# A change to a kernel

A Trainium2 kernel in raw Bass. Each change is traced through the code before it is run; then its result is given, and at the end why.

## The inputs

From the reference program:

~~~python
kernel_name = 'mk_vit_tower_cls_d1_tok_img768_r4_fd944c'
~~~

The reference program's inputs, by name, type and shape:

~~~text
x: float32 [16, 3, 96, 96]
cls_tok: float32 [1, 1, 192]
L0_tok_W: float32 [192, 3, 16, 16]
L0_tok_b: float32 [192]
L0_attn_W_q: float32 [192, 192]
L0_attn_W_k: float32 [192, 192]
L0_attn_W_v: float32 [192, 192]
L0_attn_W_o: float32 [192, 192]
L0_ffn_Wg: float32 [192, 8]
L0_ffn_bg: float32 [8]
L0_ffn_W1: float32 [8, 192, 768]
L0_ffn_b1: float32 [8, 768]
L0_ffn_W2: float32 [8, 768, 192]
L0_ffn_b2: float32 [8, 192]
~~~

## The kernel

This version passes the check below. Parts that the changes do not touch are left out, as marked.

~~~python
import concourse.bass as bass
from concourse import mybir
from contextlib import ExitStack, nullcontext
F32 = mybir.dt.float32
BF16 = mybir.dt.bfloat16
FP16 = mybir.dt.float16
F32R = mybir.dt.float32r
I32 = mybir.dt.int32
U32 = mybir.dt.uint32
ALU = mybir.AluOpType
ACT = mybir.ActivationFunctionType
AX = mybir.AxisListType
IMAGES = 16
SEQ = 37
GROUP = 3
TOK = GROUP * SEQ
N = IMAGES * SEQ
TILES = -(-N // TOK)
ROWS = [min(TOK, N - t * TOK) for t in range(TILES)]
D = 192
DA, DB = 128, D - 128
HEADS, HD = 12, 16
LH = 3
LD = LH * HD
HALF = 2 * LD
QUADS = HEADS // LH
UNITS = QUADS * GROUP
KC = 6
E = 8
F = 768
FC = F // 128
EPS = 1e-5
BLK = 128
CAP = -(-N // BLK) * BLK
MAXB = CAP // BLK
SPARE = E * CAP
NB = (2 * N - E) // BLK + E
MINB = -(-2 * N // BLK)
C_TOK, C_IDX, C_GATE, PAY = 256, 257, 259, 261
PAYS = 4
A_HI, A_LO, B_HI, B_LO, W2_HL = 0, F, 2 * F, 3 * F, 4 * F
WCOLS = 4 * F + FC * 2 * D
EARLY = 6
LG, RK = 2 * TOK, 2 * TOK + D
PC = LD + 1
BLOCK_WARM_UP = 18
WPARTS = 3
FH = F // 2
NB2 = NB + NB % 2
T_EXP, T_ROW, T_TURN, T_LIVE, T_END, T_COLS = 0, NB, 2 * NB, 3 * NB, 3 * NB + 1, 3 * NB + 3
FIRST_PARTS = {"ident": ((128, 128), F32), "image": ((TOK, GROUP), F32)}
REST_PARTS = {
# ... lines 53 to 59 left out
def part_words(shape, dt):
    n = mybir.dt.size(dt)
    for d in shape[1:]:
        n *= d
    return -(-n // 32) * 8
def words(parts):
    return sum(part_words(shape, dt) for shape, dt in parts.values())
class Region:
    def __init__(self, nc, at, end):
        self.nc, self.at, self.end = nc, at, end
    def __call__(self, name, shape, dt=F32):
        size = mybir.dt.size(dt)
        for n in shape[1:]:
            size *= n
        t = self.nc.alloc_sbuf_tensor_at(name, shape, dt, offset=self.at)
        self.at += -(-size // 32) * 32
        assert self.at <= self.end, (name, self.at, self.end)
        return t
def vit_block(nc, patches, w_tok, tok_rows, w_qkv, rope, packed_first, packed_rest, w1_a, w1_bb, w1_b, b1, w2,
              pad_rows, out):
    xs = nc.dram_tensor("dispatched", (SPARE + BLK, PAY), F32, kind="Internal").ap()
    ctx = ExitStack()
    with ctx:
        def sem(name):
            return ctx.enter_context(nc.semaphore(name))
        bank = [ctx.enter_context(nc.psum_tensor(f"bank{i}", [128, 512], F32)) for i in range(8)]
        slab = ctx.enter_context(nc.sbuf_tensor("slab", [128, (nc.sbuf_bytes_remaining - 64) // 4], F32))
# ... lines 87 to 91 left out
        def part(pack, parts, name):
            at = 0
            for other, (shape, dt) in parts.items():
                w = part_words(shape, dt)
                if other == name:
                    n = 1
                    for d in shape[1:]:
                        n *= d
                    flat = pack[0:shape[0], at:at + n * mybir.dt.size(dt) // 4]
                    return flat if dt == F32 else flat.bitcast(dt)
                at += w
# ... lines 103 to 109 left out
        b1lo_sb = keep("b1lo_sb", [E, F], F32R)
# ... lines 111 to 119 left out
        hn2t = keep("hn2t", [HALF + 1, 2, 2, TOK])
# ... lines 121 to 126 left out
        b1raw_sb = Region(nc, pay_at, keep.at)("b1raw_sb", [E, F])
# ... lines 128 to 135 left out
        b2hi_sb = keep("b2hi_sb", [128, D], F32R)
# ... lines 137 to 148 left out
        b1hi_sb = Region(nc, spent_at, after_spent)("b1hi_sb", [E, F], F32R)
        w_at = keep.at
        we = Region(nc, w_at, top)("we", [128, E, WCOLS], F32R)
# ... lines 152 to 200 left out
        ld_rest = sem("ld_rest")
# ... lines 202 to 219 left out
        p_ready = sem("p_ready")
        pt_done = sem("pt_done")
        pt_copied = sem("pt_copied")
# ... lines 223 to 235 left out
        scattered = [sem(f"scattered{b}") for b in range(PAYS)]
        out_first = sem("out_first")
        count_done = sem("count_done")
        table_ready = sem("table_ready")
        padded = sem("padded")
        w1_hi = sem("w1_hi")
        w2_hi = sem("w2_hi")
        w_raw = [sem(f"w_raw{e}") for e in range(E)]
        b1_raw = sem("b1_raw")
        b1_lo = sem("b1_lo")
        b1_rows = sem("b1_rows")
        lo_dve = sem("lo_dve")
        lo_pool = sem("lo_pool")
        early_free = sem("early_free")
        xin_ld = [sem(f"xin_ld{b}") for b in range(2)]
        xt_done = sem("xt_done")
        xhi_ready = sem("xhi_ready")
# ... lines 253 to 266 left out
        def blocks_in_use(engine):
            engine.wait_ge(table_ready, 1)
            live = engine.value_load(tablei[0:1, T_LIVE:T_LIVE + 1], min_val=MINB, max_val=NB)
            return lambda b: engine.If(live > b) if b >= MINB else nullcontext()
        block = ctx.enter_context(nc.Block())
        @block.sync
        def _(sp):
# ... lines 274 to 281 left out
            sp.dma_start(wqkv_sb[:, :, :], w_qkv).then_inc(ld_attn, 16)
            sp.dma_start(rope_sb[:, :, :], rope).then_inc(ld_rope, 16)
            sp.dma_start(rest_pack[:, :], packed_rest).then_inc(ld_rest, 16)
            sp.dma_start(b1raw_sb[:, :], b1).then_inc(b1_raw, 16)
            def load_raw(e):
                sp.dma_start(raw[e][:, A_LO:A_LO + F], w1_a[:, e, :]).then_inc(w_raw[e], 16)
                sp.dma_start(raw[e][0:DB, B_LO:B_LO + F], w1_b[:, e, :]).then_inc(w_raw[e], 16)
                sp.dma_start(raw[e][:, B_HI:B_HI + F], w1_bb[:, e, :]).then_inc(w_raw[e], 16)
                sp.dma_start(raw[e][:, W2_HL:WCOLS].rearrange("p (f c) -> p f c", c=2 * D)[:, :, D:2 * D],
                             w2[:, e, :, :]).then_inc(w_raw[e], 16)
            for e in range(EARLY):
                load_raw(e)
            for s in range(2):
                rows = xs.rearrange("(a p) c -> p a c", p=BLK)[:, s::2, :]
                sp.dma_start(rows, pad_rows[:, s:s + 1, :].to_broadcast([BLK, rows.shape[1], PAY])).then_inc(padded, 16)
            def store_h(t):
                n = ROWS[t]
                sp.wait_ge(h2_ready, t + 1)
                sp.dma_start(out[t * TOK:t * TOK + n, :], h[0:n, t, :]).then_inc(out_first, 16)
# ... lines 301 to 307 left out
            def load_block(b):
                row = sp.value_load(tablei[0:1, T_ROW + b:T_ROW + b + 1], min_val=0, max_val=SPARE)
                if b >= 2:
                    sp.wait_ge(xt_done, b - 1)
                    sp.wait_ge(gate_ready, b - 1)
                sp.dma_start(xin[:, b % 2, :], xs[bass.ds(row, BLK), :]).then_inc(xin_ld[b % 2], 16)
            for b in range(PAYS):
                sp.wait_ge(scattered[b], 32 * len(range(b, TILES, PAYS)))
            sp.wait_ge(table_ready, 1)
            load_block(0)
# ... lines 318 to 323 left out
        def _(pool):
            def root(t, rnd):
                n = ROWS[t]
                pool.wait_ge(veps_ready, rnd * TILES + t + 1)
                nc.gpsimd.tensor_tensor(rstd[0:n, t:t + 1], veps[0:n, t:t + 1], nhalf[0:n, :], ALU.pow)\
                    .then_inc(rstd_ready, 1)
            def split_w2(e):
                pool.wait_ge(w2_hi, e + 1)
                hl = we[:, e, W2_HL:WCOLS].rearrange("p (f c) -> p f c", c=2 * D)
                whole = raw[e][:, W2_HL:WCOLS].rearrange("p (f c) -> p f c", c=2 * D)
                nc.gpsimd.tensor_tensor(hl[:, :, D:2 * D], whole[:, :, D:2 * D], hl[:, :, 0:D], ALU.subtract)\
                    .then_inc(lo_pool, 1)
            def split_w1(e):
                pool.wait_ge(w1_hi, e + 1)
                nc.gpsimd.tensor_tensor(we[:, e, A_LO:A_LO + F], raw[e][:, A_LO:A_LO + F], we[:, e, A_HI:A_HI + F],
                                        ALU.subtract)
                nc.gpsimd.tensor_tensor(we[0:DB, e, B_LO:B_LO + F], raw[e][0:DB, B_LO:B_LO + F],
                                        we[0:DB, e, B_HI:B_HI + F], ALU.subtract).then_inc(lo_pool, 1)
            def bias_rows(e0, e1):
                if e1 > EARLY:
                    pool.wait_ge(early_free, 1)
                pool.dma_start(we[DB:DB + 1, e0:e1, B_LO:B_LO + F], b1[e0:e1, :]).then_inc(b1_rows, 16)
                pool.dma_start(we[DB + 1:DB + 2, e0:e1, B_LO:B_LO + F], b1lo_sb[e0:e1, :]).then_inc(b1_rows, 16)
            def dispatch(t):
                n = ROWS[t]
                pool.wait_ge(row_ready, t + 1)
                if t == 0:
                    pool.wait_ge(padded, 32)
                for j in range(2):
                    pool.indirect_dma_start(xs, bass.IndirectOffsetOnAxis(ap=rowu[0:n, t, j:j + 1], axis=0),
                                            pay[0:n, t % PAYS, :], None).then_inc(scattered[t % PAYS], 16)
            for s in range(2):
                pool.dma_start(out[N + s * BLK:N + s * BLK + BLK, :], pad_rows[:, s, 0:D]).then_inc(added[s], 16)
            pool.wait_ge(fixed, 1)
            for t in range(TILES):
                root(t, 0)
            pool.wait_ge(ld_const, 16)
            nc.gpsimd.tensor_copy(vp[:, :, :, :, LD].rearrange("p t q i -> p (t q) i"),
                                  image_sb[:, :].unsqueeze(1).to_broadcast([TOK, TILES * QUADS, GROUP]))\
                .then_inc(ones_ready, 1)
            for t in range(TILES):
                n = ROWS[t]
                pool.wait_ge(rope_ready, t + 1)
                nc.gpsimd.tensor_tensor(qk[0:n, t, :], ropec[0:n, t % 2, :], ropes[0:n, t % 2, :], ALU.add)\
                    .then_inc(qk_ready, 1)
            pool.wait_ge(b1_lo, 1)
            bias_rows(0, EARLY)
            for t in range(2):
                split_w1(t + 1)
                root(t, 1)
            root(2, 1)
            dispatch(0)
# ... lines 376 to 386 left out
            for e in range(EARLY - 1, E - 1):
                split_w2(e)
            pool.wait_ge(out_first, 16 * TILES)
            used = blocks_in_use(pool)
            pool.wait_ge(turns_ready, 1)
            ends_at = [pool.value_load(tablei[0:1, T_END + s:T_END + s + 1], min_val=16 * (MINB // 2),
                                       max_val=8 * NB2 + 16) for s in range(2)]
            for b in range(NB):
                with used(b):
                    if b >= 1:
                        turn = pool.value_load(tablei[0:1, T_TURN + b:T_TURN + b + 1], min_val=16, max_val=8 * NB2 + 16)
                    pool.wait_ge(y_ready, b + 1)
                    pool.wait_ge(gate_ready, b + 1)
                    if b >= 1:
                        pool.wait_ge(added[(b - 1) % 2], turn)
                    pool.indirect_dma_start(out, bass.IndirectOffsetOnAxis(ap=tokblk[:, b:b + 1], axis=0),
                                            y[:, b % 2, :], None, compute_op=ALU.add).then_inc(added[b % 2], 16)
            for s in range(2):
                pool.wait_ge(added[s], ends_at[s])
        @block.tensor
        def _(pe):
# ... lines 408 to 419 left out
            def normal_t(t):
                n = ROWS[t]
                bk = bank[4 + t % 2]
                pe.wait_ge(hn_ready, t + 1)
                pe.wait_ge(h_copied, min(TILES, 5 + t))
                if t >= 2:
                    pe.wait_ge(hnt_copied, t - 1)
                tr(bk[0:HALF, 0:n], hn[0:n, t, 0:HALF], ident_sb[0:n, 0:n])
                tr(bk[0:HALF, TOK:TOK + n], hn[0:n, t, HALF:D], ident_sb[0:n, 0:n]).then_inc(hnt_done, 1)
            def project(t):
                n, b = ROWS[t], t % 2
                pe.wait_ge(hnt_copied, t + 1)
                if t >= 2:
                    pe.wait_ge(rope_ready, t - 1)
                for f in range(2):
                    last = mm(bank[6 + b][0:n, 0:2 * D], hnt[:, b, f, 0:n], wqkv_sb[:, f, 0:2 * D], start=(f == 0),
                              stop=(f == 1))
                last.then_inc(qk_done, 1)
                if t >= 2:
                    pe.wait_ge(v_ready, t - 1)
                for f in range(2):
                    last = mm(bank[2 + b][0:n, 0:D], hnt[:, b, f, 0:n], wqkv_sb[:, f, 2 * D:3 * D], start=(f == 0),
                              stop=(f == 1))
                last.then_inc(v_done, 1)
            pe.wait_ge(ld_const, 16)
            normal_t(0)
            pe.wait_ge(ld_attn, 16)
            for t in range(TILES - 1):
                normal_t(t + 1)
                project(t)
            def qk_t(t):
                n = ROWS[t]
                pe.wait_ge(qk_ready, t + 1)
                if t == 0:
                    pe.wait_ge(rope_ready, TILES - 1)
                else:
                    pe.wait_ge(qs_ready, t)
                    pe.wait_ge(ks_ready, t)
                for c in range(4):
                    at = TOK * (c % 2)
                    last = tr(bank[(6, 1)[c // 2]][0:HALF, at:at + n], qk[0:n, t, HALF * c:HALF * c + HALF],
                              ident_sb[0:n, 0:n])
                last.then_inc(qkt_done, 1)
# ... lines 463 to 476 left out
                        c = slice(SEQ * i, SEQ * i + SEQ)
                        last = mm(o[:, :, c], qs[:, f, i, :, :].rearrange("p l k -> p (l k)"), ks[:, :, f, c], start=False,
                                  stop=(f == 1 and i == ni - 1))
                last.then_inc(s_done, 1)
            def probs_t(t):
                n = ROWS[t]
                pe.wait_ge(p_ready, t + 1)
                if t >= 1:
                    pe.wait_ge(pt_copied, t)
                else:
                    pe.wait_ge(v_ready, TILES - 1)
                for q in range(QUADS):
                    last = tr(bank[2][0:n, TOK * q:TOK * q + TOK], probs[:, q, 0:n], ident_sb[0:TOK, 0:TOK])
                last.then_inc(pt_done, 1)
            def values(t):
                n = ROWS[t]
                ni = n // SEQ
                pe.wait_ge(pt_copied, t + 1)
                if t == 0:
                    pe.wait_ge(ones_ready, 1)
                    pe.wait_ge(v_ready, TILES)
                    pe.wait_ge(hnt_copied, TILES)
                else:
                    pe.wait_ge(am_ready, 2 * t)
                for q in range(QUADS):
                    o = bank[3 + q // 2][0:TOK, 0:2 * GROUP * PC].rearrange("p (i g c) -> p i g c", g=2, c=PC)
                    last = mm(o[:, 0:ni, q % 2, :], pt[0:n, q, :], vp[0:n, t, q, 0:ni, :], start=True, stop=True)
                    if q % 2 == 1:
                        last.then_inc(pv_done, 1)
            def attended_t(t):
                ni = ROWS[t] // SEQ
                if t >= 1:
                    pe.wait_ge(h2_ready, t)
                else:
                    pe.wait_ge(rope_ready, TILES)
                if t >= 3:
                    pe.wait_ge(row_ready, t - 2)
                for f in range(2):
                    pe.wait_ge(am_ready, 2 * t + f + 1)
                    for i in range(ni):
                        c = f * TOK + SEQ * i
                        last = mm(bank[7][0:HALF, c:c + SEQ], am[:, f, i, :, :].rearrange("p g d -> p (g d)"), pick_sb[:, :],
                                  start=True, stop=True)
                last.then_inc(aot_done, 1)
            def out_project(t):
                n, b = ROWS[t], t % 2
                pe.wait_ge(aot_copied, t + 1)
                for f in range(2):
                    last = mm(bank[7][0:n, 2 * TOK:2 * TOK + D], aot[:, b, f, 0:n], wo_sb[:, f, :], start=(f == 0),
                              stop=(f == 1))
                last.then_inc(wo_done, 1)
            def gates_t(t):
                n = ROWS[t]
                pe.wait_ge(hn_ready, TILES + t + 1)
                if t >= 1:
                    pe.wait_ge(chosen_ready, t)
                tr(bank[5][0:HALF, 0:n], pay[0:n, t % PAYS, 0:HALF], ident_sb[0:n, 0:n])
                tr(bank[5][0:HALF, TOK:TOK + n], pay[0:n, t % PAYS, HALF:D], ident_sb[0:n, 0:n])\
                    .then_inc(hnt_done, 1)
            def logits(t):
                n, b = ROWS[t], t % 2
                pe.wait_ge(hnt_copied, TILES + t + 1)
                o = bank[5][0:n, LG:LG + E]
                mm(o, hn2t[0:HALF, b, 0, 0:n], wg_sb[0:HALF, 0, :], start=True, stop=False)
                mm(o, hn2t[:, b, 1, 0:n], wg_sb[:, 1, :], start=False, stop=True).then_inc(lg_done, 1)
            def ranks(t):
                n = ROWS[t]
                pe.wait_ge(chosen_ready, t + 1)
                pe.wait_ge(h2_ready, min(TILES, t + 3))
                if t >= 1:
                    pe.wait_ge(row_ready, t)
                o = bank[7][0:n, RK:RK + E]
                last = mm(o, before_sb[0:n, 0:n], member[0:n, t, :], start=True, stop=(t == 0))
                for u in range(t):
                    last = mm(o, onesh_sb[0:ROWS[u], 0:n], member[0:ROWS[u], u, :], start=False, stop=(u == t - 1))
                last.then_inc(rank_done, 1)
            pe.wait_ge(ld_rest, 16)
            qk_t(0)
            project(TILES - 1)
            for i in range(TILES + 1):
                if i < TILES:
                    scores(i)
                if i >= 1:
                    attended_t(i - 1)
                if i >= 2:
                    gates_t(i - 2)
                if i + 1 < TILES:
                    qk_t(i + 1)
                if i >= 1:
                    out_project(i - 1)
                if i >= 2:
                    logits(i - 2)
                if i < TILES:
                    probs_t(i)
                if i >= 3:
                    ranks(i - 3)
                if i < TILES:
                    values(i)
            ranks(TILES - 2)
            gates_t(TILES - 1)
            logits(TILES - 1)
            ranks(TILES - 1)
            for t in range(TILES):
                last = mm(bank[0][:, 0:E], onesh_sb[0:ROWS[t], :], member[0:ROWS[t], t, :],
                          start=(t == 0), stop=(t == TILES - 1))
            last.then_inc(count_done, 1)
            pe.wait_ge(table_ready, 1)
            def block_t(b):
                pe.wait_ge(xin_ld[b % 2], 16 * (b // 2 + 1))
                if b >= 1:
                    pe.wait_ge(xlo_ready, b)
                tr(bank[0][:, 0:BLK], xin[:, b % 2, 0:DA], ident_sb[:, :])
                tr(bank[0][:, BLK:2 * BLK], xin[:, b % 2, DA:2 * DA], ident_sb[:, :]).then_inc(xt_done, 1)
            def layer1(b, expert):
                pe.wait_ge(xlo_ready, b + 1)
                for hf in range(2):
                    if b >= 1:
                        pe.wait_ge(gelu_done, 2 * b - 1 + hf)
                    parts = ((xahi, A_HI), (xalo, A_HI), (xahi, A_LO), (xb1, B_HI), (xb2, B_LO))
                    for i, (x, c) in enumerate(parts):
                        rows = x.shape[0]
                        w = we[0:rows, bass.ds(expert, 1), c + hf * FH:c + hf * FH + FH].rearrange("p e c -> p (e c)")
                        last = mm(bank[1 + hf][:, 0:FH], x[:, :], w, start=(i == 0), stop=(i == 4))
                    last.then_inc(l1_done, 1)
            def hidden_t(b):
                for q, (f0, f1) in enumerate(((0, 4), (4, FC))):
                    pe.wait_ge(gelu_done, 2 * b + 2)
                    if b >= 1:
                        pe.wait_ge(htlo_ready, 2 * b - 1 + q)
                    for f in range(f0, f1):
                        last = tr(bank[3 + q][:, (f - f0) * 128:(f - f0) * 128 + 128], hid[:, f * 128:f * 128 + 128],
                                  ident_sb[:, :])
                    last.then_inc(ht_done, 1)
            def layer2(b, expert):
# ... lines 611 to 619 left out
                    w = we[:, bass.ds(expert, 1), c:c + D].rearrange("p e c -> p (e c)")
                    mm(o[:, 0:D], htlo[:, f, :], w, start=False, stop=False)
                pe.wait_ge(gate_ready, b + 1)
                mm(o[:, 0:D], taken[:, b % 3, :], b2hl_sb[:, :], start=False, stop=True).then_inc(l2_done, 1)
            def expert_of(b):
                return pe.value_load(tablei[0:1, T_EXP + b:T_EXP + b + 1], min_val=0, max_val=E - 1)
            pe.wait_ge(w1_hi, 1)
            for _ in range(BLOCK_WARM_UP):
                mm(bank[3][:, 0:FH], we[:, 0, A_HI:A_HI + 128], we[:, 0, A_HI:A_HI + FH], start=True, stop=True)
            pe.wait_ge(early_free, 1)
            block_t(0)
            pe.wait_ge(lo_dve, 10)
            pe.wait_ge(lo_pool, 6)
            pe.wait_ge(b1_rows, 64)
            pe.wait_ge(b2_split, 1)
            expert = expert_of(0)
            layer1(0, expert)
            block_t(1)
# ... lines 638 to 651 left out
        def _(act):
            fn = nc.scalar.activation
            def normal_copy(t):
                n = ROWS[t]
                act.wait_ge(hnt_done, t + 1)
                if t >= 2:
                    act.wait_ge(v_done, t - 1)
                fn(hnt[:, t % 2, :, 0:n],
                   bank[4 + t % 2][0:HALF, 0:2 * TOK].rearrange("p (f s) -> p f s", s=TOK)[:, :, 0:n], ACT.Copy)\
                    .then_inc(hnt_copied, 1)
            def v_parts(t):
                n = ROWS[t]
                act.wait_ge(v_done, t + 1)
                for i in range(n // SEQ):
                    last = fn(vp[0:n, t, :, i, 0:LD], bank[2 + t % 2][0:n, 0:D].rearrange("p (q d) -> p q d", d=LD),
                              ACT.Copy, scale=image_sb[0:n, i:i + 1])
                last.then_inc(v_ready, 1)
            def round_w1(e):
                act.wait_ge(w_raw[e], 64)
                fn(we[:, e, A_HI:A_HI + F], raw[e][:, A_LO:A_LO + F], ACT.Copy)
                fn(we[:, e, B_HI:B_HI + F], raw[e][:, B_HI:B_HI + F], ACT.Copy).then_inc(w1_hi, 1)
            def round_w2(e):
                act.wait_ge(w_raw[e], 64)
                hl = we[:, e, W2_HL:WCOLS].rearrange("p (f c) -> p f c", c=2 * D)
                whole = raw[e][:, W2_HL:WCOLS].rearrange("p (f c) -> p f c", c=2 * D)
                fn(hl[:, :, 0:D], whole[:, :, D:2 * D], ACT.Copy).then_inc(w2_hi, 1)
            act.wait_ge(fixed, 1)
            fn(preload[:, :], nhalf[:, :], ACT.Exp)
            act.wait_ge(embed_done, TILES)
            act.wait_ge(ld_const, 16)
            normal_copy(0)
            for t in range(TILES - 1):
                normal_copy(t + 1)
                v_parts(t)
                if t == 3:
                    round_w1(0)
            def copy_k(t):
                n = ROWS[t]
                act.wait_ge(qkt_done, t + 1)
                if t >= 1:
                    act.wait_ge(s_done, t)
                else:
                    act.wait_ge(ld_rest, 16)
                k = bank[1][0:HALF, 0:2 * TOK].rearrange("p (f s) -> p f s", s=TOK)[:, :, 0:n]
                for g in range(2):
                    last = fn(ks[:, g, :, 0:n], k, ACT.Copy, scale=quadmask_sb[:, g:g + 1])
                last.then_inc(ks_ready, 1)
            def exps(t):
                n = ROWS[t]
                act.wait_ge(less_ready, t + 1)
                fn(probs[:, :, 0:n], probs[:, :, 0:n], ACT.Exp).then_inc(p_ready, 1)
            def turned(t):
                n = ROWS[t]
                act.wait_ge(pt_done, t + 1)
                if t >= 1:
                    act.wait_ge(pv_done, 2 * t)
                fn(pt[0:n, :, :], bank[2][0:n, 0:4 * TOK].rearrange("p (q s) -> p q s", s=TOK), ACT.Copy)\
                    .then_inc(pt_copied, 1)
            def copy_attended(t):
                n, b = ROWS[t], t % 2
                act.wait_ge(aot_done, t + 1)
                if t >= 2:
                    act.wait_ge(wo_done, t - 1)
                fn(aot[:, b, :, 0:n], bank[7][0:HALF, 0:2 * TOK].rearrange("p (f s) -> p f s", s=TOK)[:, :, 0:n],
                   ACT.Copy).then_inc(aot_copied, 1)
            def copy_second(t):
                n, b = ROWS[t], t % 2
                act.wait_ge(hnt_done, TILES + t + 1)
                if t >= 2:
                    act.wait_ge(lg_done, t - 1)
                fn(hn2t[0:HALF, b, :, 0:n],
                   bank[5][0:HALF, 0:2 * TOK].rearrange("p (f s) -> p f s", s=TOK)[:, :, 0:n], ACT.Copy)\
                    .then_inc(hnt_copied, 1)
            def gate_exp(t):
                n = ROWS[t]
                act.wait_ge(gneg_ready, t + 1)
                fn(gexp[0:n, t, :], gmax[0:n, t, :], ACT.Exp, bias=gneg[0:n, t:t + 1],
                   accum_out=gsum[0:n, t:t + 1]).then_inc(gexp_ready, 1)
            copy_k(0)
            v_parts(TILES - 1)
            round_w2(0)
            for i in range(TILES + 2):
                if 1 <= i <= TILES:
                    copy_attended(i - 1)
                if i >= 2:
                    copy_second(i - 2)
                if i < TILES:
# ... lines 739 to 751 left out
            def tokens_high(b):
                act.wait_ge(xt_done, b + 1)
                if b >= 1:
                    act.wait_ge(l1_done, 2 * b)
                fn(xahi[:, :], bank[0][:, 0:BLK], ACT.Copy)
                fn(xb1[:, :], bank[0][:, BLK:2 * BLK], ACT.Copy)
                fn(xb2[0:DB, :], bank[0][0:DB, BLK:2 * BLK], ACT.Copy).then_inc(xhi_ready, 1)
            def gelu(b, halves=(0, 1)):
                for hf in halves:
                    act.wait_ge(l1_done, 2 * b + hf + 1)
                    if b >= 1:
                        act.wait_ge(ht_done, 2 * b)
                    else:
                        act.wait_ge(table_ready, 1)
                    fn(hid[:, hf * FH:hf * FH + FH], bank[1 + hf][:, 0:FH], ACT.Gelu).then_inc(gelu_done, 1)
            def hidden_high(b):
                for q, (f0, f1) in enumerate(((0, 4), (4, FC))):
                    act.wait_ge(ht_done, 2 * b + q + 1)
                    if b >= 1:
                        act.wait_ge(l2_done, b)
                    fn(hthi[:, f0:f1, :], bank[3 + q][:, 0:(f1 - f0) * 128].rearrange("p (f s) -> p f s", s=128),
                       ACT.Copy).then_inc(hthi_ready, 1)
            def output_cross(b):
                act.wait_ge(l2_done, b + 1)
                act.wait_ge(gate_ready, b + 1)
                if b >= 1:
                    act.wait_ge(y_ready, b)
                fn(y1[:, :], bank[6 + b % 2][:, D:2 * D], ACT.Copy, scale=gblk[:, b:b + 1]).then_inc(y1_ready, 1)
            fn(preload[:, :], nhalf[:, :], ACT.Gelu)
            tokens_high(0)
# ... lines 782 to 796 left out
        def _(dve):
            v = nc.vector
            steps = [0]
            def step(ins):
                steps[0] += 1
                ins.then_inc(dve_step, 1)
                dve.wait_ge(dve_step, steps[0])
            def norm_stats(t):
                n = ROWS[t]
                step(v.bn_stats(stats[0:n, t, :], h[0:n, t, :]))
                step(v.bn_aggr(mv[0:n, t, :], stats[0:n, t, :]))
                v.tensor_scalar(veps[0:n, t:t + 1], mv[0:n, t, 1:2], EPS, None, ALU.add).then_inc(veps_ready, 1)
            def norm_apply(t, rnd):
# ... lines 810 to 816 left out
                if t >= PAYS:
                    dve.wait_ge(scattered[t % PAYS], 32 * (t // PAYS))
                v.tensor_scalar(pay[0:n, t % PAYS, 0:D], h[0:n, t, :], mv[0:n, t, 0:1], rstd[0:n, c], ALU.subtract,
                                ALU.mult)
                v.tensor_copy(pay[0:n, t % PAYS, C_TOK:C_TOK + 1].bitcast(U32), tokids_sb[0:n, t:t + 1])
                v.tensor_scalar(pay[0:n, t % PAYS, D:D + DB], h[0:n, t, DA:D], mv[0:n, t, 0:1], rstd[0:n, c],
                                ALU.subtract, ALU.mult).then_inc(hn_ready, 1)
            v.memset(nhalf[:, :], -0.5).then_inc(fixed, 1)
            def split_w1(e):
                dve.wait_ge(w1_hi, e + 1)
                v.tensor_tensor(we[:, e, A_LO:A_LO + F], raw[e][:, A_LO:A_LO + F], we[:, e, A_HI:A_HI + F],
                                ALU.subtract)
                v.tensor_tensor(we[0:DB, e, B_LO:B_LO + F], raw[e][0:DB, B_LO:B_LO + F],
                                we[0:DB, e, B_HI:B_HI + F], ALU.subtract).then_inc(lo_dve, 1)
            for t in range(TILES + 1):
                if t < TILES:
                    n = ROWS[t]
                    if t == 0:
                        dve.wait_ge(ld_embed, 16)
                    dve.wait_ge(embed_done, t + 1)
                    v.tensor_tensor(h[0:n, t, :], bank[t][0:n, 0:D], tokrows_sb[0:n, :], ALU.add).then_inc(h_copied, 1)
# ... lines 838 to 841 left out
            def split_w2(e):
                dve.wait_ge(w2_hi, e + 1)
                hl = we[:, e, W2_HL:WCOLS].rearrange("p (f c) -> p f c", c=2 * D)
                whole = raw[e][:, W2_HL:WCOLS].rearrange("p (f c) -> p f c", c=2 * D)
                v.tensor_tensor(hl[:, :, D:2 * D], whole[:, :, D:2 * D], hl[:, :, 0:D], ALU.subtract)\
                    .then_inc(lo_dve, 1)
            def split_biases():
                dve.wait_ge(ld_rest, 16)
                step(v.tensor_copy(b2hi_sb[:, :], b2_sb[:, :]))
                v.scalar_tensor_tensor(out=b2hl_sb[:, :], in0=b2hi_sb[:, :].bitcast(F32), scalar=expertids_sb[:, 0:1],
                                       in1=b2_sb[:, :], op0=ALU.mult, op1=ALU.add).then_inc(b2_split, 1)
                dve.wait_ge(b1_raw, 16)
                step(v.tensor_copy(b1hi_sb[:, :], b1raw_sb[:, :]))
                step(v.tensor_tensor(b1lo_sb[:, :], b1raw_sb[:, :], b1hi_sb[:, :], ALU.subtract))
                v.memset(hn2t[HALF:HALF + 1, :, 1, :], 1.0).then_inc(b1_lo, 1)
            def rope(t):
                n, b = ROWS[t], t % 2
                dve.wait_ge(qk_done, t + 1)
                if t >= 2:
                    dve.wait_ge(qk_ready, t - 1)
                x = bank[6 + b][0:n, 0:2 * D].rearrange("p (a c) -> p a c", a=2)
                v.tensor_tensor(ropec[0:n, b, :].rearrange("p (a c) -> p a c", a=2), x,
                                rope_sb[0:n, 0, :].unsqueeze(1).to_broadcast([n, 2, D]), ALU.mult)
                x = bank[6 + b][0:n, 0:2 * D].rearrange("p (c s) -> p c s", s=2)
                turned = ropes[0:n, b, :].rearrange("p (c s) -> p c s", s=2)
                sn = rope_sb[0:n, 1, :].rearrange("p (c s) -> p c s", s=2)
                for a in range(2):
                    for s in range(2):
                        cs = slice(a * D // 2, (a + 1) * D // 2)
                        last = v.tensor_tensor(turned[:, cs, s], x[:, cs, 1 - s], sn[:, :, s], ALU.mult)
                last.then_inc(rope_ready, 1)
            def spread_q(t):
                n = ROWS[t]
                dve.wait_ge(qkt_done, t + 1)
                if t >= 1:
                    dve.wait_ge(s_done, t)
                m = 2 * n // SEQ
                if n == TOK:
                    q = bank[6][0:HALF, 0:2 * TOK].rearrange("p (u s) -> p u s", s=SEQ)
                    o = qs[:, :, :, :, :].rearrange("p f i l s -> p (f i) l s")
                else:
                    q = bank[6][0:HALF, 0:2 * TOK].rearrange("p (f s) -> p f s", s=TOK)[:, :, 0:SEQ]
                    o = qs[:, :, 0, :, :]
                v.tensor_tensor(o, q.unsqueeze(2).to_broadcast([HALF, m, LH, SEQ]),
                                headmask_sb[:, :].unsqueeze(1).unsqueeze(3).to_broadcast([HALF, m, LH, SEQ]), ALU.mult)\
                    .then_inc(qs_ready, 1)
            def less_max(t):
                n = ROWS[t]
                ni = n // SEQ
                u = QUADS * ni
                dve.wait_ge(s_done, t + 1)
                if t >= 1:
                    dve.wait_ge(pt_done, t)
                s = bank[0][0:TOK, 0:4 * TOK]
                p = probs[:, :, :].rearrange("p q c -> p (q c)")
                if ni == GROUP:
                    s, p = (a.rearrange("p (u k) -> p u k", k=SEQ) for a in (s, p))
                else:
                    s, p = (a.rearrange("p (q c) -> p q c", c=TOK)[:, :, 0:SEQ] for a in (s, p))
                step(v.tensor_reduce(smax[:, 0:u], s, AX.X, ALU.max))
                v.tensor_tensor(p, s, smax[:, 0:u].unsqueeze(2).to_broadcast([TOK, u, SEQ]), ALU.subtract)\
                    .then_inc(less_ready, 1)
            def norm_out(t):
                ni = ROWS[t] // SEQ
                o = [bank[3 + f][0:TOK, 0:2 * GROUP * PC].rearrange("p (u c) -> p u c", c=PC) for f in range(2)]
                r = rsum[:, :].rearrange("p (f u) -> p f u", f=2)
                w = share[:, :, :].rearrange("p (f u) l -> p f u l", f=2)
                m = 2 * ni
                us = slice(0, m)
                for f in range(2):
                    dve.wait_ge(pv_done, 2 * t + f + 1)
                    last = v.reciprocal(r[:, f, us], o[f][:, us, LD])
                step(last)
                for f in range(2):
                    last = v.tensor_tensor(w[:, f, us, :], r[:, f, us].unsqueeze(2).to_broadcast([TOK, m, LH]),
                                           image_sb[:, :].unsqueeze(1).to_broadcast([TOK, m, LH]), ALU.mult)
                step(last)
                if t >= 1:
                    dve.wait_ge(aot_done, t)
                for f in range(2):
                    v.tensor_tensor(am[:, f, 0:ni, :, :].rearrange("p i g (l d) -> p (i g) l d", d=HD),
                                    o[f][:, us, 0:LD].rearrange("p u (l d) -> p u l d", d=HD),
                                    w[:, f, us, :].unsqueeze(3).to_broadcast([TOK, m, LH, HD]), ALU.mult)\
                        .then_inc(am_ready, 1)
            def residual(t):
                n = ROWS[t]
                dve.wait_ge(wo_done, t + 1)
                v.tensor_tensor(h[0:n, t, :], bank[7][0:n, 2 * TOK:2 * TOK + D], h[0:n, t, :], ALU.add)\
                    .then_inc(h2_ready, 1)
            def second_stats(t):
                dve.wait_ge(h2_ready, t + 1)
                norm_stats(t)
# ... lines 934 to 948 left out
            def gates(t):
                n = ROWS[t]
                dve.wait_ge(gexp_ready, t + 1)
                step(v.reciprocal(grec[0:n, t:t + 1], gsum[0:n, t:t + 1]))
                v.tensor_scalar(pay[0:n, t % PAYS, C_GATE:C_GATE + 2], gexp[0:n, t, 0:2], grec[0:n, t:t + 1], None,
                                ALU.mult)
            def rows(t):
                n, b = ROWS[t], t % 2
                dve.wait_ge(rank_done, t + 1)
                step(v.tensor_tensor(rowof[0:n, t, :], bank[7][0:n, RK:RK + E], rowbase_sb[0:n, :], ALU.add))
                step(v.tensor_tensor(rowsel[0:n, b, :, :], chosen[0:n, t, :, :],
                                     rowof[0:n, t, :].unsqueeze(1).to_broadcast([n, 2, E]), ALU.mult))
                step(v.tensor_reduce(rowf[0:n, t, :], rowsel[0:n, b, :, :], AX.X, ALU.add))
                v.tensor_copy(rowu[0:n, t, :], rowf[0:n, t, :]).then_inc(row_ready, 1)
            dve.wait_ge(ld_rope, 16)
            rope(0)
            rope(1)
            split_biases()
            for t in range(2, TILES - 1):
                rope(t)
            spread_q(0)
            rope(TILES - 1)
            split_w1(0)
            for i in range(TILES + 1):
                if i >= 1:
                    norm_out(i - 1)
                if i < TILES:
                    less_max(i)
                if i + 1 < TILES:
                    spread_q(i + 1)
                if i < EARLY - 1:
                    split_w2(i)
                if i == TILES:
                    dve.wait_ge(aot_done, TILES)
                    v.memset(xb2[DB:DB + 2, :].bitcast(F32), 1.0).then_inc(early_free, 1)
                if i >= 1:
                    residual(i - 1)
# ... lines 986 to 1029 left out
            def tokens_low(b):
                dve.wait_ge(xhi_ready, b + 1)
                v.tensor_tensor(xalo[:, :], bank[0][:, 0:BLK], xahi[:, :], ALU.subtract)
                v.tensor_tensor(xb1[DB:128, :], bank[0][DB:128, BLK:2 * BLK], xb1[DB:128, :], ALU.subtract)\
                    .then_inc(xlo_ready, 1)
            def block_gates(b):
                x = xin[:, b % 2, :]
                dve.wait_ge(xin_ld[b % 2], 16 * (b // 2 + 1))
                v.tensor_scalar(taken[:, b % 3, :], expertids_sb[:, 2:2 + BLK], table[:, b:b + 1], None, ALU.is_equal)
                v.tensor_copy(tokblk[:, b:b + 1], x[:, C_TOK:C_TOK + 1].bitcast(U32))
                step(v.scalar_tensor_tensor(out=gsel[:, b % 2, :], in0=x[:, C_IDX:C_IDX + 2],
                                            scalar=table[:, b:b + 1], in1=x[:, C_GATE:C_GATE + 2],
                                            op0=ALU.is_equal, op1=ALU.mult))
                v.tensor_tensor(gblk[:, b:b + 1], gsel[:, b % 2, 0:1], gsel[:, b % 2, 1:2], ALU.add)\
                    .then_inc(gate_ready, 1)
            def hidden_low(b):
                for q, (f0, f1) in enumerate(((0, 4), (4, FC))):
                    dve.wait_ge(hthi_ready, 2 * b + q + 1)
                    v.tensor_tensor(htlo[:, f0:f1, :],
                                    bank[3 + q][:, 0:(f1 - f0) * 128].rearrange("p (f s) -> p f s", s=128),
                                    hthi[:, f0:f1, :], ALU.subtract).then_inc(htlo_ready, 1)
            def output(b):
                dve.wait_ge(y1_ready, b + 1)
                if b >= 2:
                    dve.wait_ge(added[b % 2], 16 * (b // 2 + 1))
                v.scalar_tensor_tensor(out=y[:, b % 2, :], in0=bank[6 + b % 2][:, 0:D], scalar=gblk[:, b:b + 1],
                                       in1=y1[:, :], op0=ALU.mult, op1=ALU.add).then_inc(y_ready, 1)
# ... lines 1057 to 1069 left out
def packed(parts, arrays):
    import numpy as np
    assert list(parts) == list(arrays)
    rows = []
    for name, (shape, dt) in parts.items():
        a = np.ascontiguousarray(arrays[name], dtype=mybir.dt.np(dt)).reshape(len(arrays[name]), -1)
        body = a.view(np.uint8)
        room = np.zeros((128, 4 * part_words(shape, dt)), np.uint8)
        room[:body.shape[0], :body.shape[1]] = body
        rows.append(room)
    return np.ascontiguousarray(np.concatenate(rows, axis=1)).view(np.float32)
def constants(w_o, w_g, b_g, b2):
# ... lines 1082 to 1099 left out
    rest = {
# ... lines 1101 to 1107 left out
        "iota": np.tile(np.arange(E), (128, 1)),
# ... lines 1109 to 1111 left out
        "row_base": np.tile(CAP * np.arange(E), (128, 1)),
        "steps": np.tile(BLK * np.arange(MAXB), (128, 1)),
        "lower8": np.tile(np.tril(np.ones((E, E)))[None], (128, 1, 1)),
        "block_ids": np.tile(np.concatenate([np.arange(NB2), turn, np.full(NB, 16)]), (128, 1)),
        "b2": np.concatenate([b2, b2, np.zeros((128 - 2 * E, D), b2.dtype)]),
        "expert_ids": np.concatenate([np.repeat([0.0, -1.0, 0.0], [E, E, 128 - 2 * E])[:, None], np.zeros((128, 1)),
                                      np.tile(np.concatenate([np.arange(E), np.arange(E), np.full(128 - 2 * E, -1)])
# ... lines 1119 to 1127 left out
def laid_out(x, cls_tok, L0_tok_W, L0_tok_b, L0_attn_W_q, L0_attn_W_k, L0_attn_W_v, L0_attn_W_o, L0_ffn_Wg,
# ... lines 1129 to 1139 left out
    return {
        "patches": cols.reshape(TILES, TOK, KC, 128).transpose(0, 3, 2, 1),
        "w_tok": wt.reshape(D, KC, 128).transpose(2, 1, 0),
        "tok_rows": np.tile(np.concatenate([cls_tok.reshape(1, D), np.tile(bt, (SEQ - 1, 1))]), (GROUP, 1)),
# ... lines 1144 to 1150 left out
_INS = ["patches", "w_tok", "tok_rows", "w_qkv", "rope", "packed_first", "packed_rest", "w1_a", "w1_bb", "w1_b", "b1",
        "w2", "pad_rows"]
def kernel(**inputs):
# ... lines 1154 to 1159 left out
    for name in _INS:
        a = np.ascontiguousarray(given[name])
        arrays[f"in_{name}"] = a
        args.append(nc.dram_tensor(f"in_{name}", a.shape, mybir.dt.from_np(a.dtype), kind="ExternalInput").ap())
    out = nc.dram_tensor("out_y", (N + 2 * BLK, D), F32, kind="ExternalOutput").ap()
# ... lines 1165 to 1168 left out
~~~

## The check

Each version is built for the chip and then run in the instruction-level simulator with its race detector on. The run must end, and the outputs must be finite and agree with the reference within bounds. A version can fail by a data race, a semaphore race, a deadlock, NaN or inf, wrong values, a read of memory that it has not written, or a refusal by the build. The simulator fills memory that was never written with NaN and refuses most reads of bytes that still belong to an earlier tile.

## Change 1, to the kernel above

~~~diff
--- before.py
+++ after.py
@@ -43,7 +43,7 @@
 EARLY = 6
 LG, RK = 2 * TOK, 2 * TOK + D
 PC = LD + 1
-BLOCK_WARM_UP = 18
+FILL_PROBS, FILL_VALUES, FILL_ATTENDED, FILL_TABLE, FILL_LANDED, FILL_FIRST = 1, 1, 3, 20, 7, 5
 WPARTS = 3
 FH = F // 2
 NB2 = NB + NB % 2
@@ -242,7 +242,10 @@
         w2_hi = sem("w2_hi")
         w_raw = [sem(f"w_raw{e}") for e in range(E)]
         b1_raw = sem("b1_raw")
+        b1_hi = sem("b1_hi")
         b1_lo = sem("b1_lo")
+        b2_hi = sem("b2_hi")
+        ones_row = sem("ones_row")
         b1_rows = sem("b1_rows")
         lo_dve = sem("lo_dve")
         lo_pool = sem("lo_pool")
@@ -361,12 +364,14 @@
             nc.gpsimd.tensor_copy(vp[:, :, :, :, LD].rearrange("p t q i -> p (t q) i"),
                                   image_sb[:, :].unsqueeze(1).to_broadcast([TOK, TILES * QUADS, GROUP]))\
                 .then_inc(ones_ready, 1)
+            pool.wait_ge(b1_hi, 1)
+            nc.gpsimd.tensor_tensor(b1lo_sb[:, :], b1raw_sb[:, :], b1hi_sb[:, :], ALU.subtract).then_inc(b1_lo, 1)
+            pool.wait_ge(b1_lo, 1)
             for t in range(TILES):
                 n = ROWS[t]
                 pool.wait_ge(rope_ready, t + 1)
                 nc.gpsimd.tensor_tensor(qk[0:n, t, :], ropec[0:n, t % 2, :], ropes[0:n, t % 2, :], ALU.add)\
                     .then_inc(qk_ready, 1)
-            pool.wait_ge(b1_lo, 1)
             bias_rows(0, EARLY)
             for t in range(2):
                 split_w1(t + 1)
@@ -441,6 +446,10 @@
                     last = mm(bank[2 + b][0:n, 0:D], hnt[:, b, f, 0:n], wqkv_sb[:, f, 2 * D:3 * D], start=(f == 0),
                               stop=(f == 1))
                 last.then_inc(v_done, 1)
+            def fill(bk, times):
+                for _ in range(times):
+                    mm(bank[bk][:, 0:4 * 128], identh_sb[0:TOK, :],
+                       onesh_sb[:, :].unsqueeze(1).to_broadcast([TOK, 4, 128]), start=True, stop=True)
             pe.wait_ge(ld_const, 16)
             normal_t(0)
             pe.wait_ge(ld_attn, 16)
@@ -480,24 +489,26 @@
                 last.then_inc(s_done, 1)
             def probs_t(t):
                 n = ROWS[t]
-                pe.wait_ge(p_ready, t + 1)
                 if t >= 1:
                     pe.wait_ge(pt_copied, t)
                 else:
                     pe.wait_ge(v_ready, TILES - 1)
+                fill(2, 4 if t == 0 else FILL_PROBS)
+                pe.wait_ge(p_ready, t + 1)
                 for q in range(QUADS):
                     last = tr(bank[2][0:n, TOK * q:TOK * q + TOK], probs[:, q, 0:n], ident_sb[0:TOK, 0:TOK])
                 last.then_inc(pt_done, 1)
             def values(t):
                 n = ROWS[t]
                 ni = n // SEQ
-                pe.wait_ge(pt_copied, t + 1)
                 if t == 0:
                     pe.wait_ge(ones_ready, 1)
                     pe.wait_ge(v_ready, TILES)
                     pe.wait_ge(hnt_copied, TILES)
                 else:
                     pe.wait_ge(am_ready, 2 * t)
+                fill(3, FILL_VALUES)
+                pe.wait_ge(pt_copied, t + 1)
                 for q in range(QUADS):
                     o = bank[3 + q // 2][0:TOK, 0:2 * GROUP * PC].rearrange("p (i g c) -> p i g c", g=2, c=PC)
                     last = mm(o[:, 0:ni, q % 2, :], pt[0:n, q, :], vp[0:n, t, q, 0:ni, :], start=True, stop=True)
@@ -511,6 +522,7 @@
                     pe.wait_ge(rope_ready, TILES)
                 if t >= 3:
                     pe.wait_ge(row_ready, t - 2)
+                fill(7, FILL_ATTENDED)
                 for f in range(2):
                     pe.wait_ge(am_ready, 2 * t + f + 1)
                     for i in range(ni):
@@ -535,6 +547,8 @@
                     .then_inc(hnt_done, 1)
             def logits(t):
                 n, b = ROWS[t], t % 2
+                if t == 0:
+                    pe.wait_ge(ones_row, 1)
                 pe.wait_ge(hnt_copied, TILES + t + 1)
                 o = bank[5][0:n, LG:LG + E]
                 mm(o, hn2t[0:HALF, b, 0, 0:n], wg_sb[0:HALF, 0, :], start=True, stop=False)
@@ -551,6 +565,7 @@
                     last = mm(o, onesh_sb[0:ROWS[u], 0:n], member[0:ROWS[u], u, :], start=False, stop=(u == t - 1))
                 last.then_inc(rank_done, 1)
             pe.wait_ge(ld_rest, 16)
+            fill(0, 3)
             qk_t(0)
             project(TILES - 1)
             for i in range(TILES + 1):
@@ -565,6 +580,8 @@
                 if i >= 1:
                     out_project(i - 1)
                 if i >= 2:
+                    if i == TILES:
+                        fill(0, 3)
                     logits(i - 2)
                 if i < TILES:
                     probs_t(i)
@@ -572,14 +589,19 @@
                     ranks(i - 3)
                 if i < TILES:
                     values(i)
+            fill(0, 4)
             ranks(TILES - 2)
+            fill(0, 4)
             gates_t(TILES - 1)
+            fill(0, 2)
             logits(TILES - 1)
+            fill(0, 4)
             ranks(TILES - 1)
             for t in range(TILES):
                 last = mm(bank[0][:, 0:E], onesh_sb[0:ROWS[t], :], member[0:ROWS[t], t, :],
                           start=(t == 0), stop=(t == TILES - 1))
             last.then_inc(count_done, 1)
+            fill(3, 12)
             pe.wait_ge(table_ready, 1)
             def block_t(b):
                 pe.wait_ge(xin_ld[b % 2], 16 * (b // 2 + 1))
@@ -623,11 +645,13 @@
                 mm(o[:, 0:D], taken[:, b % 3, :], b2hl_sb[:, :], start=False, stop=True).then_inc(l2_done, 1)
             def expert_of(b):
                 return pe.value_load(tablei[0:1, T_EXP + b:T_EXP + b + 1], min_val=0, max_val=E - 1)
-            pe.wait_ge(w1_hi, 1)
-            for _ in range(BLOCK_WARM_UP):
-                mm(bank[3][:, 0:FH], we[:, 0, A_HI:A_HI + 128], we[:, 0, A_HI:A_HI + FH], start=True, stop=True)
+            fill(3, FILL_TABLE)
+            for b in range(PAYS):
+                pe.wait_ge(scattered[b], 32 * len(range(b, TILES, PAYS)))
+            fill(3, FILL_LANDED)
             pe.wait_ge(early_free, 1)
             block_t(0)
+            fill(3, FILL_FIRST)
             pe.wait_ge(lo_dve, 10)
             pe.wait_ge(lo_pool, 6)
             pe.wait_ge(b1_rows, 64)
@@ -677,14 +701,20 @@
                 fn(hl[:, :, 0:D], whole[:, :, D:2 * D], ACT.Copy).then_inc(w2_hi, 1)
             act.wait_ge(fixed, 1)
             fn(preload[:, :], nhalf[:, :], ACT.Exp)
+            act.wait_ge(b1_raw, 16)
+            fn(b1hi_sb[:, :], b1raw_sb[:, :], ACT.Copy).then_inc(b1_hi, 1)
+            act.wait_ge(ld_rest, 16)
+            fn(b2hi_sb[:, :], b2_sb[:, :], ACT.Copy).then_inc(b2_hi, 1)
             act.wait_ge(embed_done, TILES)
             act.wait_ge(ld_const, 16)
             normal_copy(0)
             for t in range(TILES - 1):
                 normal_copy(t + 1)
                 v_parts(t)
+                if t == 1:
+                    round_w1(0)
                 if t == 3:
-                    round_w1(0)
+                    round_w2(0)
             def copy_k(t):
                 n = ROWS[t]
                 act.wait_ge(qkt_done, t + 1)
@@ -729,7 +759,6 @@
                    accum_out=gsum[0:n, t:t + 1]).then_inc(gexp_ready, 1)
             copy_k(0)
             v_parts(TILES - 1)
-            round_w2(0)
             for i in range(TILES + 2):
                 if 1 <= i <= TILES:
                     copy_attended(i - 1)
@@ -822,12 +851,16 @@
                 v.tensor_scalar(pay[0:n, t % PAYS, D:D + DB], h[0:n, t, DA:D], mv[0:n, t, 0:1], rstd[0:n, c],
                                 ALU.subtract, ALU.mult).then_inc(hn_ready, 1)
             v.memset(nhalf[:, :], -0.5).then_inc(fixed, 1)
-            def split_w1(e):
+            def split_w1a(e):
                 dve.wait_ge(w1_hi, e + 1)
                 v.tensor_tensor(we[:, e, A_LO:A_LO + F], raw[e][:, A_LO:A_LO + F], we[:, e, A_HI:A_HI + F],
                                 ALU.subtract)
+            def split_w1b(e):
                 v.tensor_tensor(we[0:DB, e, B_LO:B_LO + F], raw[e][0:DB, B_LO:B_LO + F],
                                 we[0:DB, e, B_HI:B_HI + F], ALU.subtract).then_inc(lo_dve, 1)
+            def split_w1(e):
+                split_w1a(e)
+                split_w1b(e)
             for t in range(TILES + 1):
                 if t < TILES:
                     n = ROWS[t]
@@ -845,15 +878,10 @@
                 whole = raw[e][:, W2_HL:WCOLS].rearrange("p (f c) -> p f c", c=2 * D)
                 v.tensor_tensor(hl[:, :, D:2 * D], whole[:, :, D:2 * D], hl[:, :, 0:D], ALU.subtract)\
                     .then_inc(lo_dve, 1)
-            def split_biases():
-                dve.wait_ge(ld_rest, 16)
-                step(v.tensor_copy(b2hi_sb[:, :], b2_sb[:, :]))
+            def split_b2():
+                dve.wait_ge(b2_hi, 1)
                 v.scalar_tensor_tensor(out=b2hl_sb[:, :], in0=b2hi_sb[:, :].bitcast(F32), scalar=expertids_sb[:, 0:1],
                                        in1=b2_sb[:, :], op0=ALU.mult, op1=ALU.add).then_inc(b2_split, 1)
-                dve.wait_ge(b1_raw, 16)
-                step(v.tensor_copy(b1hi_sb[:, :], b1raw_sb[:, :]))
-                step(v.tensor_tensor(b1lo_sb[:, :], b1raw_sb[:, :], b1hi_sb[:, :], ALU.subtract))
-                v.memset(hn2t[HALF:HALF + 1, :, 1, :], 1.0).then_inc(b1_lo, 1)
             def rope(t):
                 n, b = ROWS[t], t % 2
                 dve.wait_ge(qk_done, t + 1)
@@ -963,12 +991,12 @@
             dve.wait_ge(ld_rope, 16)
             rope(0)
             rope(1)
-            split_biases()
-            for t in range(2, TILES - 1):
-                rope(t)
+            rope(2)
+            rope(3)
+            split_w1a(0)
+            rope(4)
             spread_q(0)
             rope(TILES - 1)
-            split_w1(0)
             for i in range(TILES + 1):
                 if i >= 1:
                     norm_out(i - 1)
@@ -976,6 +1004,9 @@
                     less_max(i)
                 if i + 1 < TILES:
                     spread_q(i + 1)
+                if i == 0:
+                    split_w1b(0)
+                    split_b2()
                 if i < EARLY - 1:
                     split_w2(i)
                 if i == TILES:
~~~

### Trace

1. The hunks, in order.
 - Constants: `BLOCK_WARM_UP` goes; six `FILL_*` counts arrive.
 - Semaphores: `b1_hi`, `b2_hi` and `ones_row` are new.
 - Pool: `b1lo_sb` is now computed on Pool after `b1_hi`, ahead of the `qk` loop; `wait_ge(b1_lo, 1)` moves up.
 - PE: a helper `fill(bk, times)` writes all of a bank from `identh_sb` and `onesh_sb`. Calls go to banks 0, 2, 3 and 7, and waits are reordered around them in `probs_t` and `values`.
 - PE `logits`: at t == 0 there is a new `wait_ge(ones_row, 1)`.
 - PE before the blocks: the warm-up and its `w1_hi` wait go; waits on `scattered` arrive.
 - ACT: writes `b1hi_sb` and `b2hi_sb` early; `round_w1(0)` and `round_w2(0)` move up.
 - DVE: `split_w1` is divided in two; `split_biases` becomes `split_b2`, losing the two `b1` steps and `v.memset(hn2t[HALF:HALF + 1, :, 1, :], 1.0)`; the call order changes.

2. Sizes first. N = 16*37 = 592 and TOK = 111, so TILES = 6 and ROWS = 111 five times, then 37.

3. The `b1` chain. ACT waits `b1_raw` 16, writes `b1hi_sb` and increments `b1_hi`. Pool waits `b1_hi` 1, subtracts into `b1lo_sb`, increments `b1_lo`, and waits for it before the DMA in `bias_rows`. Every operand is SBUF, legal for Pool. `b1_lo` has one producer, since the old one was in the removed DVE memset. Is there a cycle? SP issues the `b1` load without needing Pool or ACT in the printed lines, so none is seen. `b1hi_sb` lies at `spent_at`, a reused range of which some other users are in omitted lines; ACT now writes it before `embed_done`. Whether that is too early cannot be read from what is printed.

4. The `b2` chain. ACT waits `ld_rest` 16, writes `b2hi_sb`, increments `b2_hi`; DVE waits `b2_hi` 1 in `split_b2` before reading it and then increments `b2_split`. PE still waits `b2_split` 1. This closes.

5. `split_w1` on DVE. `split_w1a(0)` waits `w1_hi` 1; `split_w1b(0)` comes later on the same queue, so that wait still covers it and `lo_dve` still gets one increment. `round_w1(0)` at t == 1 precedes `round_w2(0)` at t == 3, and each raises its own semaphore once for expert 0. PE's thresholds of 10 and 6 see the same number of increments.

6. Fills on bank 0: does any fill collide with a reader? DVE reads bank 0 as an embedding result, and `normal_t` waits `h_copied` of at least 5, which covers tile 0 before `fill(0, 3)` ahead of `qk_t(0)`. Later `less_max(t)` reads bank 0. The fill at i == 6 follows `probs_t(5)`, which waits `p_ready` 6. That count comes from ACT's `exps(5)`, which waits `less_ready` 6, raised by the last read of bank 0. The bank is free there.

7. Fills on bank 2. At t = 0 the fill follows `v_ready` 5, and tile 4 is the last V tile in bank 2 (tile 5 uses bank 3). At t = 1 to 5 it follows `pt_copied` t, raised by ACT's read of the previous tile. The real transposes follow later on PE, and the Trainium skill's tensor page states that MATMULs start and complete in program order.

8. Fills on bank 3. In `values(0)` the fill follows `v_ready` 6, past the last V reader of the bank. For t = 3 it follows `am_ready` 6, meaning both halves of tile 2 were consumed. After the counts, `fill(3, 12)` comes after `attended_t(5)`, which waited `am_ready` 12. Each real group restarts with `start=True`.

9. Fills on bank 7. `attended_t(0)` waits `rope_ready` 6, so the last odd rope tile was read. Later tiles wait `h2_ready` t, and from t = 3 `row_ready` t - 2: for t = 5, `row_ready` 3 covers `ranks(2)`, issued one trip earlier at i = 5. These close too. The shapes of `identh_sb` and `onesh_sb` are in omitted lines 53 to 59 and around, and are not guessed at.

10. The wait on `ones_row`. The only lines of the whole diff naming it are `ones_row = sem("ones_row")` and `pe.wait_ge(ones_row, 1)`. Could omitted code raise it? The name is created by this change and omitted lines are untouched by it, so none of them can hold an increment. The added lines raise `b1_hi`, `b1_lo`, `b2_hi`, and in moved form `lo_dve` and `b2_split`; none raises `ones_row`. Its value therefore stays 0.

11. When is it met? At i = 2, `if i >= 2:` calls `logits(0)`. PE has issued `scores(2)`, `attended_t(1)`, `gates_t(0)`, `qk_t(3)` and `out_project(1)`, then stops on `ones_row` >= 1. `probs_t(2)` is never issued, so `pt_done` stays at 2. ACT stops in `turned(2)` at `pt_done` 3, and DVE, needing `gexp_ready` or `pv_done`, follows. `lg_done` never rises, so nothing gets routed and SP waits for `scattered` for ever.

12. The companion loss. The removed memset was the printed writer of row HALF of `hn2t[:, :, 1, :]`; `copy_second` writes only `hn2t[0:HALF, ...]`, while `logits` reads `hn2t[:, b, 1, 0:n]`, 97 rows. No added line writes that row. It would be an unwritten read, but that matmul sits behind the wait of step 11 and is never reached.

13. Weighing. The missing increment is certain on every schedule, at the first `logits`. The unwritten row lies behind it. The early write of `b1hi_sb` in the reused range is only a possibility, resting on omitted lines. The fills and the split chains close. The forecast is a run that stops with PE waiting on `ones_row`.

Verdict before the run: it deadlocks (chance of passing: 2 in 100).

### Result

The version deadlocked.

~~~text
DeadlockException: Deadlock detected!
simulate(): machine quiescent with 18 timeline(s) still parked — deadlock:
  core 0 I-1165: parked on SemWait { wait: SyncWait { sync_type: semaphore, id: 170, ant_name: Some("ones_row"), wait_mode: sem_ge_imm, wait_value: Some(1), wait_reg: None }, receive_overhead_ns: 12 }
  core 0 I-183: parked on SemWait { wait: SyncWait { sync_type: semaphore, id: 140, ant_name: Some("h2_ready"), wait_mode: sem_ge_imm, wait_value: Some(3), wait_reg: None }, receive_overhead_ns: 0 }
  core 0 I-3999: parked on SemWait { wait: SyncWait { sync_type: semaphore, id: 133, ant_name: Some("pt_done"), wait_mode: sem_ge_imm, wait_value: Some(3), wait_reg: None }, receive_overhead_ns: 4 }
  core 0 I-4717: parked on SemWait { wait: SyncWait { sync_type: semaphore, id: 141, ant_name: Some("lg_done"), wait_mode: sem_ge_imm, wait_value: Some(1), wait_reg: None }, receive_overhead_ns: 7 }
[cut]
~~~

## Why change 1 failed

Another version passed the same check. Against the failing version:

~~~diff
--- before.py
+++ after.py
@@ -1007,6 +1007,8 @@
                 if i == 0:
                     split_w1b(0)
                     split_b2()
+                    dve.wait_ge(b1_lo, 1)
+                    v.memset(hn2t[HALF:HALF + 1, :, 1, :], 1.0).then_inc(ones_row, 1)
                 if i < EARLY - 1:
                     split_w2(i)
                 if i == TILES:
~~~

The change creates `ones_row = sem("ones_row")` and adds `pe.wait_ge(ones_row, 1)` at t == 0 in `logits`, but no printed line increments it. Lines left out cannot either: the diff leaves them unchanged, and the name is new with it. The semaphore stays 0.

At i = 2 PE issues `scores(2)`, `attended_t(1)`, `gates_t(0)`, `qk_t(3)` and `out_project(1)`, then parks: I-1165 on `ones_row` 1. `probs_t(2)` is never issued, so `pt_done` stays 2 and ACT's `turned(2)` parks on 3 (likely I-3999). `lg_done` stays 0; I-4717, likely DVE in left-out code, parks on 1. `residual(2)` never runs, so `h2_ready` stays 2; I-183, likely SP's `store_h(2)`, parks on 3.

The memset removed with `split_biases` is the producer in the version that passed. The repair restores it with `.then_inc(ones_row, 1)` behind `dve.wait_ge(b1_lo, 1)`. That cures the hang and writes row `HALF` of `hn2t` again.

The rule comes from the code: a wait with no increment cannot be met. A chip would hang too (not run); the Trainium skill's hang page lists unsatisfiable semaphore waits as a cause.

The trace in hindsight. The forecast was right, by the true cause; steps 10 and 11 decided it. Step 11 misplaces two followers. "SP waits for `scattered` for ever" is false: the message has a wait on `h2_ready` 3, likely SP's `store_h(2)`, which comes earlier on that queue. "DVE, needing `gexp_ready` or `pv_done`" is likely false: the parked wait is `lg_done` 1, and ACT and PE are parked elsewhere.

Step 12's unwritten row is a second fault by the printed code, masked by the hang and so not run; the passing version writes the row. The early `b1hi_sb` write left open in step 3 stays in the passing version, so the simulator accepts it; its placement rests on left-out lines. The fill steps 6 to 9 recount correctly, and those fills also stand in the version that passed.

To carry over. When a change adds a semaphore and removes a block that produced data, list every line naming the new semaphore, and check that an increment exists and that each removed write has a new home.
